# Gated convolutional cross-attention and gated SiLU feed-forward with residuals, sixteen tiles

A Trainium2 kernel in raw Bass, and a series of changes to it. Each change is traced through the code, then its result is given.

The kernel handles 16 tiles of 128 rows by 256 columns in steps numbered by k: steps -2 to 5 and 14 to 17 are unrolled, and a loop covers 6 to 13. In step k the engines normalise tile k + 2, form and split the products `kv` for tile k + 1, and convolve, halve and sum tile k into `x1`, while a pair of earlier tiles passes through the feed-forward units and `down`. TensorE multiplies float32r high and low halves into `conv` and `unit_ps`, and turns and sums float32 tiles into `turn_ps` and `out_ps`; the four together fill the eight PSUM banks. ScalarE makes the high halves, evacuates the transposed `v` and applies SiLU, VectorE and GpSimd do the elementwise work, and SyncE moves tiles through four slots of `ins`. Counting semaphores order all of it: each wait names the step, block or unit whose increment it needs, so every producer must issue the counted increments for each item, in order.

## The inputs

The reference program's inputs, by name, type and shape:

~~~text
x: float32 [16, 128, 256]
fside_S2_0: float32 [128]
ctx_2048: float32 [16, 128, 256]
g_xattn: float32 [1]
g_ffn: float32 [1]
L0_xattn_k: float32 [16, 256]
L0_ffn_gate_w: float32 [704, 256]
L0_ffn_up_w: float32 [704, 256]
L0_ffn_down_w: float32 [256, 704]
L0_ffn_gate_s: float32 [704]
L0_ffn_up_s: float32 [704]
L0_ffn_down_s: float32 [256]
~~~

## The kernel

This version passes the check below.

~~~python
from contextlib import ExitStack
import concourse.bass as bass
from concourse import mybir
B, D, L = 16, 128, 256
NH = 8
H = D // NH
INTER = 704
P = 128
MB = L // P
EPS = 1e-5
PAIRS = NH * B * NH
BANK = 512
KC = L // P
FULL = INTER // P
REST = INTER - FULL * P
NU = FULL + 1
GU = 2 * INTER
TOK = 2 * P
SLOTS = 4
PACK = 4 * L + 4
BIAS = 4 * L
WARM = 5
PAD = 2
GX, GF, GS, US = 0, 1, 2, 2 + NU
SCAL = 2 + 2 * NU
F32 = mybir.dt.float32
F32R = mybir.dt.float32r
ALU = mybir.AluOpType
ACT = mybir.ActivationFunctionType
def count(i, k, per=1, done=0):
    return i * (SLOTS * per) + (k * per + done)
def units(i, pair, done):
    return i * (2 * NU) + (pair // 2 * NU + done)
def has(i, k):
    return not isinstance(i, int) or 0 <= SLOTS * i + k < H
def need(eng, sem, value):
    if not isinstance(value, int) or value > 0:
        eng.wait_ge(sem, value)
def flamingo(nc, packed, scalars, gate_up_w, down_w, down_s, out):
    with ExitStack() as ctx:
        def sb(name, shape, dt=F32):
            return ctx.enter_context(nc.sbuf_tensor(name, shape, dt))
        def sem(name):
            return ctx.enter_context(nc.semaphore(name))
        ins = sb("ins", [P, SLOTS, PACK])
        xs = sb("xs", [P, SLOTS, L])
        x1 = sb("x1", [P, SLOTS, L])
        stats = sb("stats", [P, 2, 6])
        mv = sb("mv", [P, 2, 2])
        var_eps = sb("var_eps", [P, 2, 1])
        rstd = sb("rstd", [P, 2, 1])
        carrier = sb("carrier", [P, 2])
        minus_half = sb("minus_half", [P, 1])
        v = sb("v", [P, 2, L])
        vb = sb("vb", [P, 2, L])
        vbc = sb("vbc", [P, 2, L])
        skip = sb("skip", [P, 2, L])
        vT = sb("vT", [P, 2, MB * P])
        kv = sb("kv", [P, MB, PAIRS])
        kv_hi = sb("kv_hi", [P, 2, MB, PAIRS], F32R)
        kv_lo = sb("kv_lo", [P, 2, MB, PAIRS], F32R)
        T_hi = sb("T_hi", [P, 2, L], F32R)
        T_lo = sb("T_lo", [P, 2, L], F32R)
        z = sb("z", [P, MB, PAIRS])
        xn = sb("xn", [P, 2, L])
        xT_hi = sb("xT_hi", [P, KC, TOK], F32R)
        xT_lo = sb("xT_lo", [P, KC, TOK], F32R)
        gate = sb("gate", [P, 2, TOK])
        h = sb("h", [P, 2, TOK])
        h_hi = sb("h_hi", [P, NU, TOK], F32R)
        h_lo = sb("h_lo", [P, NU, TOK], F32R)
        res = sb("res", [P, 2, L])
        scal = sb("scal", [P, SCAL])
        tanh_g = sb("tanh_g", [P, 2])
        wgu = sb("wgu", [P, KC, GU])
        wgu_hi = sb("wgu_hi", [P, KC, GU], F32R)
        wgu_lo = sb("wgu_lo", [P, KC, GU], F32R)
        wd = sb("wd", [P, NU, L])
        wd_s = sb("wd_s", [P, L])
        wd_hi = sb("wd_hi", [P, NU, L], F32R)
        wd_lo = sb("wd_lo", [P, NU, L], F32R)
        ident = sb("ident", [P, P])
        same_b = sb("same_b", [P, P])
        conv = ctx.enter_context(nc.psum_tensor("conv", [P, MB, PAIRS], F32))
        unit_ps = ctx.enter_context(nc.psum_tensor("unit_ps", [P, 2, BANK], F32))
        turn_ps = ctx.enter_context(nc.psum_tensor("turn_ps", [P, BANK], F32))
        out_ps = ctx.enter_context(nc.psum_tensor("out_ps", [P, BANK], F32))
        in_loaded = [sem(f"in_loaded{s}") for s in range(SLOTS)]
        scal_loaded, wgu_loaded, wd_loaded = sem("scal_loaded"), sem("wgu_loaded"), sem("wd_loaded")
        first_x_loaded = sem("first_x_loaded")
        ident_ready, same_b_ready, const_step = sem("ident_ready"), sem("same_b_ready"), sem("const_step")
        tanh_ready, zero_ready = sem("tanh_ready"), sem("zero_ready")
        wgu_hi_ready, wgu_lo_ready = sem("wgu_hi_ready"), sem("wgu_lo_ready")
        wd_s_ready, wd_scaled, wd_hi_ready, wd_lo_ready = (
            sem("wd_s_ready"), sem("wd_scaled"), sem("wd_hi_ready"), sem("wd_lo_ready"))
        ln1_step, ln1_ready, half_ready = sem("ln1_step"), sem("ln1_ready"), sem("half_ready")
        v_ready, vb_ready, vbc_ready = sem("v_ready"), sem("vb_ready"), sem("vbc_ready")
        vT_done, vT_ready = sem("vT_done"), sem("vT_ready")
        skip_done, skip_ready, xs_ready = sem("skip_done"), sem("skip_ready"), sem("xs_ready")
        kv_ready, kv_hi_ready, kv_lo_ready = sem("kv_ready"), sem("kv_hi_ready"), sem("kv_lo_ready")
        T_hi_ready, T_lo_ready = sem("T_hi_ready"), sem("T_lo_ready")
        conv_done, z_ready, z_halved, mix_done, x1_ready = (
            sem("conv_done"), sem("z_ready"), [sem(f"z_halved{m}") for m in range(MB)], sem("mix_done"), sem("x1_ready"))
        ln2_step, ln2_ready = sem("ln2_step"), sem("ln2_ready")
        xn_ready, xT_done, xT_hi_ready, xT_lo_ready = (
            sem("xn_ready"), sem("xT_done"), sem("xT_hi_ready"), sem("xT_lo_ready"))
        unit_done, silu_ready = sem("unit_done"), sem("silu_ready")
        h_ready, h_hi_ready, h_lo_ready, h_rest_ready = (
            sem("h_ready"), sem("h_hi_ready"), sem("h_lo_ready"), sem("h_rest_ready"))
        down_done, res_ready = sem("down_done"), sem("res_ready")
        res_free = [sem(f"res_free{s}") for s in range(2)]
        def x_row(k):
            return ins[:, k % SLOTS, 0:L]
        def c_row(k):
            return ins[:, k % SLOTS, L:2 * L]
        def c_T(k, m):
            return ins[:, k % SLOTS, 2 * L + m * P:2 * L + (m + 1) * P]
        def T(k):
            return ins[:, k % SLOTS, 3 * L:4 * L]
        def bias(k):
            return ins[:, k % SLOTS, BIAS:BIAS + 1]
        def over_j(a):
            return a.rearrange("p (b i) -> p i b", i=NH).unsqueeze(3).broadcast_to([P, NH, B, NH])
        def over_i(a):
            return a.unsqueeze(1).broadcast_to([P, NH, P])
        def by_i(a):
            return a.rearrange("p (i n) -> p i n", i=NH)
        def by_ibj(a):
            return a.rearrange("p (i b j) -> p i b j", i=NH, b=B)
        def halve(eng, ops, i, k, m):
            if not has(i, k):
                return
            eng.wait_ge(z_ready, count(i, k, MB, m + 1))
            ops.tensor_tensor(z[:, m, 0:PAIRS // 2], z[:, m, 0:PAIRS // 2], z[:, m, PAIRS // 2:PAIRS],
                              ALU.add).then_inc(z_halved[m], 1)
        def steps(run):
            for k in range(-2, 2 + SLOTS):
                run(0, k)
            with nc.Fori(1, (H - 4) // SLOTS, engines=[run.engine]) as i:
                for k in range(2, 2 + SLOTS):
                    run(i, k)
            for k in range(H - 2, H + 2):
                run(0, k)
        block = ctx.enter_context(nc.Block())
        @block.sync
        def _(sp):
            def load(i, k):
                if not has(i, k):
                    return
                row = (i * SLOTS + k) * P
                need(sp, x1_ready, count(i, k - SLOTS, 1, 1))
                sp.dma_start(ins[:, k % SLOTS, :], packed[bass.ds(row, P), :]
                             ).then_inc(in_loaded[k % SLOTS], 16)
            def store(i, k):
                for s in range(2):
                    row = (i * SLOTS + k + s) * P
                    sp.wait_ge(res_ready, count(i, k + s, 1, 1))
                    sp.dma_start(out[bass.ds(row, P), :], res[:, s, :]).then_inc(res_free[s], 16)
            sp.dma_start(ins[:, 0, 0:L], packed[0:P, 0:L]).then_inc(first_x_loaded, 16)
            sp.dma_start(ins[:, 0, L:PACK], packed[0:P, L:PACK]).then_inc(in_loaded[0], 16)
            sp.dma_start(scal[:, :], scalars).then_inc(scal_loaded, 16)
            load(0, 1)
            load(0, 2)
            sp.dma_start(wgu[:, :, :], gate_up_w).then_inc(wgu_loaded, 16)
            load(0, 3)
            sp.wait_ge(zero_ready, 1)
            sp.dma_start(wd[:, 0:FULL, :], down_w[0:FULL * P, :].rearrange("(c p) n -> p c n", p=P)
                         ).then_inc(wd_loaded, 16)
            sp.dma_start(wd[P - REST:P, FULL, :], down_w[FULL * P:INTER, :]).then_inc(wd_loaded, 16)
            sp.dma_start(wd_s[:, :], down_s).then_inc(wd_loaded, 16)
            load(0, 4)
            load(0, 5)
            def turn(i, pair):
                load(i, pair + 6)
                load(i, pair + 7)
                store(i, pair)
            with nc.Fori(0, H // SLOTS - 2, engines=[mybir.EngineType.SP]) as i:
                turn(i, 0)
                turn(i, 2)
            for pair in range(H - 2 * SLOTS, H, 2):
                turn(0, pair)
            for s in range(2):
                sp.wait_ge(res_free[s], 16 * (H // 2 + 1))
        @block.gpsimd
        def _(pool):
            nc.gpsimd.memset(minus_half[:, :], -0.5).then_inc(half_ready, 1)
            nc.gpsimd.memset(ident[:, :], 0.0).then_inc(const_step, 1)
            nc.gpsimd.memset(same_b[:, :], 1.0).then_inc(const_step, 1)
            pool.wait_ge(const_step, 2)
            nc.gpsimd.affine_select(out=ident[:, :], in_=ident[:, :], compare_op=ALU.not_equal, fill=1.0, base=0,
                                    pattern=[[-1, P]], channel_multiplier=1).then_inc(ident_ready, 1)
            sb3 = same_b[:, :].rearrange("p (b j) -> p b j", j=NH)
            nc.gpsimd.affine_select(out=sb3, in_=sb3, compare_op=ALU.is_ge, fill=0.0, base=0,
                                    pattern=[[-NH, B], [0, NH]], channel_multiplier=1).then_inc(const_step, 1)
            pool.wait_ge(const_step, 3)
            nc.gpsimd.affine_select(out=sb3, in_=sb3, compare_op=ALU.is_ge, fill=0.0, base=NH - 1,
                                    pattern=[[NH, B], [0, NH]], channel_multiplier=-1).then_inc(same_b_ready, 1)
            def inverse_std(i, k, which, step, ready):
                if not has(i, k):
                    return
                if isinstance(i, int) and k == 0:
                    pool.wait_ge(half_ready, 1)
                pool.wait_ge(step, count(i, k, 4, 4))
                nc.gpsimd.tensor_tensor(rstd[:, which, :], var_eps[:, which, :], minus_half[:, :], ALU.pow
                                        ).then_inc(ready, 1)
            def products(i, k, m):
                if not has(i, k):
                    return
                if m == 0:
                    pool.wait_ge(vT_ready, count(i, k, 1, 1))
                need(pool, kv_lo_ready, count(i, k - 1, MB, m + 1))
                nc.gpsimd.tensor_tensor(by_ibj(kv[:, m, :]), over_j(vT[:, k % 2, m * P:(m + 1) * P]),
                                        c_T(k, m).rearrange("p (b j) -> p b j", j=NH).unsqueeze(1)
                                        .broadcast_to([P, NH, B, NH]), ALU.mult).then_inc(kv_ready, 1)
            def split_T(i, k):
                if not has(i, k):
                    return
                pool.wait_ge(T_hi_ready, count(i, k, 1, 1))
                nc.gpsimd.tensor_tensor(T_lo[:, k % 2, :], T(k), T_hi[:, k % 2, :].bitcast(F32),
                                        ALU.subtract).then_inc(T_lo_ready, 1)
            def skip_terms(i, k):
                if not has(i, k):
                    return
                pool.wait_ge(vb_ready, count(i, k, 1, 1))
                need(pool, skip_done, count(i, k - 2, 1, 1))
                nc.gpsimd.tensor_tensor(vbc[:, k % 2, :], vb[:, k % 2, :], c_row(k), ALU.mult
                                        ).then_inc(vbc_ready, 1)
            def add_skip(i, k):
                if not has(i, k):
                    return
                pool.wait_ge(skip_ready, count(i, k, 1, 1))
                need(pool, x1_ready, count(i, k - SLOTS, 1, 1))
                nc.gpsimd.tensor_tensor(xs[:, k % SLOTS, :], x_row(k), skip[:, k % 2, :], ALU.add
                                        ).then_inc(xs_ready, 1)
            def h_low(i, pair, u):
                pool.wait_ge(h_hi_ready, units(i, pair, u + 1))
                nc.gpsimd.tensor_tensor(h_lo[:, u, :], h[:, u % 2, :], h_hi[:, u, :].bitcast(F32),
                                        ALU.subtract).then_inc(h_lo_ready, 1)
            def run(i, k):
                ffn = k >= 2
                pair = k - 2 - k % 2
                once = isinstance(i, int) and k < SLOTS
                if k == -1 or k > 0 and k % 2 == 0:
                    products(i, k + 1, 0)
                inverse_std(i, k + 2, 0, ln1_step, ln1_ready)
                if k == -1:
                    split_T(0, 0)
                    products(0, 0, 1)
                    skip_terms(0, 0)
                    skip_terms(0, 1)
                    products(0, 1, 0)
                elif k >= 0 and k % 2 == 0:
                    halve(pool, nc.gpsimd, i, k, 0)
                    products(i, k + 1, 1)
                    split_T(i, k + 1)
                    if k == 0:
                        add_skip(0, 0)
                    add_skip(i, k + 1)
                    skip_terms(i, k + 2)
                    if ffn:
                        h_low(i, pair, 0)
                    products(i, k + 2, 0)
                    if ffn:
                        h_low(i, pair, 1)
                        h_low(i, pair, 2)
                elif k >= 0:
                    if ffn:
                        h_low(i, pair, 3)
                    products(i, k + 1, 1)
                    if ffn:
                        h_low(i, pair, 4)
                    skip_terms(i, k + 2)
                    add_skip(i, k + 1)
                    split_T(i, k + 1)
                inverse_std(i, k, 1, ln2_step, ln2_ready)
            run.engine = mybir.EngineType.Pool
            steps(run)
        @block.scalar
        def _(act):
            def times_bias(i, k):
                if not has(i, k):
                    return
                need(act, vbc_ready, count(i, k - 2, 1, 1))
                act.wait_ge(v_ready, count(i, k, 1, 1))
                nc.scalar.activation(vb[:, k % 2, :], v[:, k % 2, :], ACT.Copy, scale=bias(k)
                                     ).then_inc(vb_ready, 1)
            def copy_vT(i, k):
                if not has(i, k):
                    return
                act.wait_ge(vT_done, count(i, k, 1, 1))
                need(act, kv_ready, count(i, k - 2, MB, MB))
                nc.scalar.activation(vT[:, k % 2, :], turn_ps[:, 0:L], ACT.Copy).then_inc(vT_ready, 1)
            def kv_high(i, k, m):
                if not has(i, k):
                    return
                act.wait_ge(kv_ready, count(i, k, MB, m + 1))
                need(act, conv_done, count(i, k - 2, MB, MB))
                nc.scalar.activation(kv_hi[:, k % 2, m, :], kv[:, m, :], ACT.Copy).then_inc(kv_hi_ready, 1)
            def T_high(i, k):
                if not has(i, k):
                    return
                lap = 16 * (i + k // SLOTS + 1) if isinstance(i, int) else (i + (k // SLOTS + 1)) * 16
                act.wait_ge(in_loaded[k % SLOTS], lap)
                need(act, conv_done, count(i, k - 2, MB, MB))
                nc.scalar.activation(T_hi[:, k % 2, :], T(k), ACT.Copy).then_inc(T_hi_ready, 1)
            def xT_high(i, k):
                if not has(i, k):
                    return
                act.wait_ge(xT_done, count(i, k, 1, 1))
                nc.scalar.activation(xT_hi[:, :, (k % 2) * P:(k % 2 + 1) * P],
                                     turn_ps[:, 0:L].rearrange("p (c n) -> p c n", c=KC), ACT.Copy
                                     ).then_inc(xT_hi_ready, 1)
            def silu(i, pair, u):
                rows = REST if u == FULL else P
                lo = P - rows
                act.wait_ge(unit_done, units(i, pair, u + 1))
                need(act, h_ready, units(i, pair, u - 1 + PAD))
                nc.scalar.activation(gate[lo:P, u % 2, :], unit_ps[0:rows, u % 2, 0:TOK], ACT.Silu,
                                     scale=scal[0:rows, GS + u:GS + u + 1]).then_inc(silu_ready, 1)
            def h_high(i, pair, u):
                lo = P - REST if u == FULL else 0
                act.wait_ge(h_ready, units(i, pair, u + 1 + PAD))
                nc.scalar.activation(h_hi[lo:P, u, :], h[lo:P, u % 2, :], ACT.Copy).then_inc(h_hi_ready, 1)
            def gate_up_high(c):
                nc.scalar.activation(wgu_hi[:, c, :], wgu[:, c, :], ACT.Copy).then_inc(wgu_hi_ready, 1)
            def run(i, k):
                ffn = k >= 2
                pair = k - 2 - k % 2
                once = isinstance(i, int) and k < SLOTS
                if k == -2:
                    act.wait_ge(scal_loaded, 16)
                    nc.scalar.activation(tanh_g[:, :], scal[:, GX:GF + 1], ACT.Tanh).then_inc(tanh_ready, 1)
                if k % 2 == 0:
                    xT_high(i, k - 1)
                T_high(i, k + 1)
                if ffn and k % 2 == 1:
                    silu(i, pair, 4)
                kv_high(i, k + 1, 0)
                times_bias(i, k + 2)
                if ffn and k % 2 == 1:
                    h_high(i, pair, 4)
                    copy_vT(i, k + 2)
                    silu(i, pair, 5)
                    xT_high(i, k - 1)
                    h_high(i, pair, 5)
                if not ffn or k % 2 == 1:
                    kv_high(i, k + 1, 1)
                if ffn and k % 2 == 0:
                    silu(i, pair, 0)
                    copy_vT(i, k + 2)
                    h_high(i, pair, 0)
                    kv_high(i, k + 1, 1)
                    silu(i, pair, 1)
                    h_high(i, pair, 1)
                    silu(i, pair, 2)
                    h_high(i, pair, 2)
                    silu(i, pair, 3)
                    h_high(i, pair, 3)
                elif not ffn:
                    copy_vT(i, k + 2)
                    if k % 2 == 1:
                        xT_high(i, k - 1)
                if k == -1:
                    act.wait_ge(wgu_loaded, 16)
                    gate_up_high(0)
                if k == 0:
                    gate_up_high(1)
                if once and k == 2:
                    act.wait_ge(wd_scaled, 1)
                    nc.scalar.activation(wd_hi[:, :, :], wd[:, :, :], ACT.Copy).then_inc(wd_hi_ready, 1)
            run.engine = mybir.EngineType.Activation
            steps(run)
        @block.vector
        def _(dve):
            nc.vector.memset(wd[:, FULL, :], 0.0).then_inc(zero_ready, 1)
            nc.vector.memset(h_hi[0:P - REST, FULL, :].bitcast(F32), 0.0).then_inc(h_ready, 1)
            for s in range(2):
                nc.vector.memset(res[:, s, :], 0.0).then_inc(res_free[s], 16)
            nc.vector.memset(h_lo[0:P - REST, FULL, :].bitcast(F32), 0.0).then_inc(h_ready, 1)
            def statistics(i, k, which, src, step):
                nc.vector.bn_stats(stats[:, which, :], src).then_inc(step, 1)
                dve.wait_ge(step, count(i, k, 4, 1))
                nc.vector.tensor_copy(carrier[:, which:which + 1], stats[:, which, 0:1]).then_inc(step, 1)
                nc.vector.bn_aggr(mv[:, which, :], stats[:, which, :]).then_inc(step, 1)
                dve.wait_ge(step, count(i, k, 4, 3))
                nc.vector.tensor_scalar(var_eps[:, which, :], mv[:, which, 1:2], EPS, None, ALU.add
                                        ).then_inc(step, 1)
            def normalize1(i, k):
                if not has(i, k):
                    return
                dve.wait_ge(ln1_ready, count(i, k, 1, 1))
                need(dve, vT_done, count(i, k - 2, 1, 1))
                need(dve, vb_ready, count(i, k - 2, 1, 1))
                nc.vector.tensor_scalar(v[:, k % 2, :], x_row(k), mv[:, 0, 0:1], rstd[:, 0, :], ALU.subtract,
                                        ALU.mult).then_inc(v_ready, 1)
            def normalize2(i, k):
                if not has(i, k):
                    return
                dve.wait_ge(ln2_ready, count(i, k, 1, 1))
                need(dve, xT_done, count(i, k - 2, 1, 1))
                nc.vector.tensor_scalar(xn[:, k % 2, :], x1[:, k % SLOTS, :], mv[:, 1, 0:1], rstd[:, 1, :],
                                        ALU.subtract, ALU.mult).then_inc(xn_ready, 1)
            def stats1(i, k):
                if not has(i, k):
                    return
                lap = 16 * (i + k // SLOTS + 1) if isinstance(i, int) else (i + (k // SLOTS + 1)) * 16
                if isinstance(i, int) and k == 0:
                    dve.wait_ge(first_x_loaded, 16)
                else:
                    dve.wait_ge(in_loaded[k % SLOTS], lap)
                need(dve, v_ready, count(i, k - 1, 1, 1))
                statistics(i, k, 0, x_row(k), ln1_step)
            def kv_low(i, k, m):
                if not has(i, k):
                    return
                dve.wait_ge(kv_hi_ready, count(i, k, MB, m + 1))
                nc.vector.tensor_tensor(kv_lo[:, k % 2, m, :], kv[:, m, :], kv_hi[:, k % 2, m, :].bitcast(F32),
                                        ALU.subtract).then_inc(kv_lo_ready, 1)
            def times_c(i, k, m):
                if not has(i, k):
                    return
                dve.wait_ge(conv_done, count(i, k, MB, m + 1))
                need(dve, mix_done, count(i, k - 1, 1, 1))
                nc.vector.tensor_tensor(by_ibj(z[:, m, :]), by_ibj(conv[:, m, :]), over_j(c_T(k, m)),
                                        ALU.mult).then_inc(z_ready, 1)
            def skip_product(i, k):
                if not has(i, k):
                    return
                dve.wait_ge(skip_done, count(i, k, 1, 1))
                need(dve, xs_ready, count(i, k - 2, 1, 1))
                if isinstance(i, int) and k == 0:
                    dve.wait_ge(tanh_ready, 1)
                nc.vector.scalar_tensor_tensor(out=skip[:, k % 2, :], in0=turn_ps[:, 0:L], scalar=tanh_g[:, 0:1],
                                               in1=c_row(k), op0=ALU.mult, op1=ALU.mult).then_inc(skip_ready, 1)
            def residual1(i, k):
                if not has(i, k):
                    return
                dve.wait_ge(mix_done, count(i, k, 1, 1))
                dve.wait_ge(xs_ready, count(i, k, 1, 1))
                nc.vector.scalar_tensor_tensor(out=x1[:, k % SLOTS, :], in0=out_ps[:, 0:L], scalar=tanh_g[:, 0:1],
                                               in1=xs[:, k % SLOTS, :], op0=ALU.mult, op1=ALU.add
                                               ).then_inc(x1_ready, 1)
            def stats2(i, k):
                if not has(i, k):
                    return
                dve.wait_ge(x1_ready, count(i, k, 1, 1))
                need(dve, xn_ready, count(i, k - 1, 1, 1))
                statistics(i, k, 1, x1[:, k % SLOTS, :], ln2_step)
            def xT_low(i, k):
                if not has(i, k):
                    return
                dve.wait_ge(xT_hi_ready, count(i, k, 1, 1))
                sl = slice((k % 2) * P, (k % 2 + 1) * P)
                nc.vector.tensor_tensor(xT_lo[:, :, sl], turn_ps[:, 0:L].rearrange("p (c n) -> p c n", c=KC),
                                        xT_hi[:, :, sl].bitcast(F32), ALU.subtract).then_inc(xT_lo_ready, 1)
            def times_up(i, pair, u):
                lo = P - REST if u == FULL else 0
                at = 0 if u == FULL else TOK
                dve.wait_ge(silu_ready, units(i, pair, u + 1))
                if u >= 2 or isinstance(i, int):
                    need(dve, h_lo_ready, i * (2 * FULL) + (pair // 2 * FULL + max(u - 1, 0)))
                nc.vector.scalar_tensor_tensor(out=h[lo:P, u % 2, :], in0=unit_ps[lo:P, u % 2, at:at + TOK],
                                               scalar=scal[lo:P, US + u:US + u + 1], in1=gate[lo:P, u % 2, :],
                                               op0=ALU.mult, op1=ALU.mult).then_inc(h_ready, 1)
            def h_low_rest(i, pair):
                dve.wait_ge(h_hi_ready, units(i, pair, NU))
                nc.vector.tensor_tensor(h_lo[P - REST:P, FULL, :], h[P - REST:P, FULL % 2, :],
                                        h_hi[P - REST:P, FULL, :].bitcast(F32), ALU.subtract
                                        ).then_inc(h_rest_ready, 1)
            def residual2(i, pair, s):
                tile = pair + s
                dve.wait_ge(down_done, count(i, tile, 1, 1))
                dve.wait_ge(res_free[s], (i * 2 + (pair // 2 + 1)) * 16)
                nc.vector.tensor_tensor(res[:, s, :], unit_ps[:, s, 0:L], x1[:, tile % SLOTS, :], ALU.add
                                        ).then_inc(res_ready, 1)
            def gate_up_low(c):
                dve.wait_ge(wgu_hi_ready, c + 1)
                nc.vector.tensor_tensor(wgu_lo[:, c, :], wgu[:, c, :], wgu_hi[:, c, :].bitcast(F32),
                                        ALU.subtract).then_inc(wgu_lo_ready, 1)
            def scale_down():
                dve.wait_ge(wd_loaded, 3 * 16)
                dve.wait_ge(tanh_ready, 1)
                nc.vector.tensor_scalar(wd_s[:, :], wd_s[:, :], tanh_g[:, 1:2], None, ALU.mult
                                        ).then_inc(wd_s_ready, 1)
                dve.wait_ge(wd_s_ready, 1)
                nc.vector.tensor_tensor(wd[:, :, :], wd[:, :, :], wd_s[:, :].unsqueeze(1)
                                        .broadcast_to([P, NU, L]), ALU.mult).then_inc(wd_scaled, 1)
            def down_low():
                dve.wait_ge(wd_hi_ready, 1)
                nc.vector.tensor_tensor(wd_lo[:, :, :], wd[:, :, :], wd_hi[:, :, :].bitcast(F32),
                                        ALU.subtract).then_inc(wd_lo_ready, 1)
            def run(i, k):
                ffn = k >= 2
                pair = k - 2 - k % 2
                once = isinstance(i, int) and k < SLOTS
                stats1(i, k + 2)
                if k == 0:
                    skip_product(0, 0)
                times_c(i, k, 0)
                if k % 2 == 0:
                    xT_low(i, k - 1)
                if ffn and k % 2 == 1:
                    times_up(i, pair, 4)
                if k % 2 == 1:
                    halve(dve, nc.vector, i, k, 0)
                normalize1(i, k + 2)
                if not ffn or k % 2 == 0:
                    kv_low(i, k + 1, 0)
                if k == 0:
                    skip_product(0, 1)
                times_c(i, k, 1)
                if ffn and k % 2 == 0:
                    times_up(i, pair, 0)
                halve(dve, nc.vector, i, k, 1)
                if not ffn or k % 2 == 0:
                    kv_low(i, k + 1, 1)
                if k % 2 == 0:
                    if ffn:
                        times_up(i, pair, 1)
                    residual1(i, k)
                    stats2(i, k)
                    if ffn:
                        times_up(i, pair, 2)
                    if k >= 0:
                        skip_product(i, k + 2)
                    if ffn:
                        times_up(i, pair, 3)
                    normalize2(i, k)
                else:
                    if ffn:
                        times_up(i, pair, 5)
                    xT_low(i, k - 1)
                    if once and k == 1:
                        gate_up_low(0)
                    if once and k == 3:
                        down_low()
                    if ffn:
                        h_low_rest(i, pair)
                    residual1(i, k)
                    stats2(i, k)
                    if ffn:
                        kv_low(i, k + 1, 0)
                        kv_low(i, k + 1, 1)
                        residual2(i, pair, 0)
                    if k >= 0:
                        skip_product(i, k + 2)
                    normalize2(i, k)
                    if ffn:
                        residual2(i, pair, 1)
                if once and k == 1:
                    gate_up_low(1)
                if once and k == 2:
                    scale_down()
            run.engine = mybir.EngineType.DVE
            steps(run)
        @block.tensor
        def _(pe):
            def split_product(dest, w_hi, w_lo, a_hi, a_lo, first, last):
                nc.tensor.matmul(dest, w_hi, a_hi, start=first, stop=False)
                nc.tensor.matmul(dest, w_hi, a_lo, start=False, stop=False)
                return nc.tensor.matmul(dest, w_lo, a_hi, start=False, stop=last)
            def convolve(i, k, lb):
                if not has(i, k):
                    return
                if lb == 0:
                    pe.wait_ge(T_lo_ready, count(i, k, 1, 1))
                    pe.wait_ge(T_hi_ready, count(i, k, 1, 1))
                pe.wait_ge(kv_hi_ready, count(i, k, MB, lb + 1))
                pe.wait_ge(kv_lo_ready, count(i, k, MB, lb + 1))
                need(pe, z_ready, count(i, k - 1, MB, lb + 1))
                for half in range(PAIRS // BANK):
                    sl = slice(half * BANK, (half + 1) * BANK)
                    for m in range(lb + 1):
                        cols = slice((lb - m) * P, (lb - m + 1) * P)
                        last = split_product(conv[:, lb, sl], T_hi[:, k % 2, cols], T_lo[:, k % 2, cols],
                                             kv_hi[:, k % 2, m, sl], kv_lo[:, k % 2, m, sl], m == 0, m == lb)
                last.then_inc(conv_done, 1)
            def sum_heads(i, k, lb):
                if not has(i, k):
                    return
                pe.wait_ge(z_halved[lb], count(i, k, 1, 1))
                if lb == 0:
                    need(pe, x1_ready, count(i, k - 1, 1, 1))
                for n in range(NH // 2):
                    last = nc.tensor.matmul(out_ps[:, lb * P:(lb + 1) * P], z[:, lb, n * P:(n + 1) * P],
                                            ident[:, :], start=(n == 0), stop=(n == NH // 2 - 1),
                                            is_transpose=True)
                if lb == MB - 1:
                    last.then_inc(mix_done, 1)
            def turn_v(i, k):
                if not has(i, k):
                    return
                pe.wait_ge(v_ready, count(i, k, 1, 1))
                if isinstance(i, int) and k == 0:
                    pe.wait_ge(ident_ready, 1)
                if isinstance(i, int) and k == 1:
                    pe.wait_ge(vT_ready, 1)
                else:
                    need(pe, skip_ready, count(i, k - 1, 1, 1))
                if k % 2 == 0:
                    need(pe, xT_lo_ready, count(i, k - 3, 1, 1))
                for m in range(MB):
                    last = nc.tensor.transpose(turn_ps[:, m * P:(m + 1) * P], v[:, k % 2, m * P:(m + 1) * P],
                                               ident[:, :])
                last.then_inc(vT_done, 1)
            def turn_x(i, k):
                if not has(i, k):
                    return
                pe.wait_ge(xn_ready, count(i, k, 1, 1))
                if k % 2 == 1:
                    need(pe, skip_ready, min(count(i, k + 2, 1, 1), H) if isinstance(i, int)
                         else count(i, k + 2, 1, 1))
                else:
                    need(pe, vT_ready, min(count(i, k + 3, 1, 1), H) if isinstance(i, int)
                         else count(i, k + 3, 1, 1))
                for m in range(KC):
                    last = nc.tensor.transpose(turn_ps[:, m * P:(m + 1) * P], xn[:, k % 2, m * P:(m + 1) * P],
                                               ident[:, :])
                last.then_inc(xT_done, 1)
            def sum_skip(i, k):
                if not has(i, k):
                    return
                pe.wait_ge(vbc_ready, count(i, k, 1, 1))
                if isinstance(i, int) and k == 0:
                    pe.wait_ge(same_b_ready, 1)
                if isinstance(i, int) and k == 0:
                    pe.wait_ge(vT_ready, 2)
                elif isinstance(i, int) and k == 1:
                    pe.wait_ge(skip_ready, 1)
                else:
                    pe.wait_ge(vT_ready, count(i, k, 1, 1))
                if k % 2 == 1:
                    need(pe, xT_lo_ready, count(i, k - 3, 1, 1))
                nc.tensor.matmul(turn_ps[:, 0:L], same_b[:, :], vbc[:, k % 2, :], start=True, stop=True
                                 ).then_inc(skip_done, 1)
            def gate_up_chunk(dest, at, w):
                for c in range(KC):
                    last = split_product(dest, wgu_hi[:, c, at:at + w], wgu_lo[:, c, at:at + w],
                                         xT_hi[:, c, :], xT_lo[:, c, :], c == 0, c == KC - 1)
                return last
            def unit(i, pair, u):
                if u == 0:
                    pe.wait_ge(xT_hi_ready, count(i, pair + 1, 1, 1))
                    pe.wait_ge(xT_lo_ready, count(i, pair + 1, 1, 1))
                need(pe, h_ready, units(i, pair, u - 1 + PAD))
                bank = unit_ps[:, u % 2, :]
                last = gate_up_chunk(bank[:, 0:TOK], 2 * u * P, P)
                if u < FULL:
                    last = gate_up_chunk(bank[:, TOK:2 * TOK], (2 * u + 1) * P, P)
                last.then_inc(unit_done, 1)
            def down(i, pair, s, part=range(NU)):
                dest = unit_ps[:, s, 0:L]
                sl = slice(s * P, (s + 1) * P)
                if 0 in part:
                    pe.wait_ge(h_ready, units(i, pair, NU - 1 + s + PAD))
                if s == 0 and 0 in part:
                    pe.wait_ge(wd_hi_ready, 1)
                    pe.wait_ge(wd_lo_ready, 1)
                for u in part:
                    if s == 0 and u in (0, FULL - 1, FULL):
                        done = FULL - 1 if u == 0 else u + 1
                        pe.wait_ge(h_hi_ready, units(i, pair, done))
                        if u < FULL:
                            pe.wait_ge(h_lo_ready, i * (2 * FULL) + (pair // 2 * FULL + done))
                        else:
                            pe.wait_ge(h_rest_ready, i * 2 + (pair // 2 + 1))
                    nc.tensor.matmul(dest, h_hi[:, u, sl], wd_hi[:, u, :], start=(u == 0), stop=False)
                    nc.tensor.matmul(dest, h_hi[:, u, sl], wd_lo[:, u, :], start=False, stop=False)
                    last = nc.tensor.matmul(dest, h_lo[:, u, sl], wd_hi[:, u, :], start=False, stop=(u == NU - 1))
                if NU - 1 in part:
                    last.then_inc(down_done, 1)
            def keep_warm():
                for n in range(WARM):
                    nc.tensor.matmul(out_ps[:, 0:P], ident[:, :], ident[:, :], start=True, stop=True)
            def run(i, k):
                ffn = k >= 2
                pair = k - 2 - k % 2
                once = isinstance(i, int) and k < SLOTS
                convolve(i, k, 0)
                if k == 0:
                    sum_skip(0, 0)
                if k % 2 == 0:
                    turn_x(i, k - 1)
                if ffn and k % 2 == 1:
                    unit(i, pair, 4)
                convolve(i, k, 1)
                if k == 0:
                    sum_skip(0, 1)
                if once and k == 2:
                    pe.wait_ge(wgu_hi_ready, KC)
                    pe.wait_ge(wgu_lo_ready, KC)
                if ffn and k % 2 == 0:
                    unit(i, pair, 0)
                sum_heads(i, k, 0)
                turn_v(i, k + 2)
                if k < 0:
                    keep_warm()
                if k % 2 == 0:
                    if ffn:
                        unit(i, pair, 1)
                    sum_heads(i, k, 1)
                    if ffn:
                        unit(i, pair, 2)
                    if k >= 0:
                        sum_skip(i, k + 2)
                    if ffn:
                        unit(i, pair, 3)
                else:
                    if ffn:
                        unit(i, pair, 5)
                    turn_x(i, k - 1)
                    if ffn:
                        down(i, pair, 0, range(FULL - 1))
                    sum_heads(i, k, 1)
                    if ffn:
                        down(i, pair, 0, range(FULL - 1, NU))
                    if k >= 0:
                        sum_skip(i, k + 2)
                    if ffn:
                        down(i, pair, 1)
            run.engine = mybir.EngineType.PE
            steps(run)
def kernel(**inputs):
    import numpy as np
    import concourse.bacc as bacc
    from concourse.bass_utils import run_bass_kernel_spmd
    def tiles(a):
        return a.reshape(B, H, NH, L).transpose(1, 0, 2, 3).reshape(H, P, L)
    x, c = tiles(np.asarray(inputs["x"])), tiles(np.asarray(inputs["ctx_2048"]))
    cT = c.reshape(H, P, MB, P).transpose(0, 3, 2, 1).reshape(H, P, L)
    bias = np.broadcast_to(np.asarray(inputs["fside_S2_0"]).reshape(H, 1, NH), (H, B, NH)).reshape(H, P, 1)
    k_padded = np.concatenate([np.zeros((H, P - 1), np.float32), np.asarray(inputs["L0_xattn_k"])], axis=1)
    toeplitz = np.stack([k_padded[:, P - 1 - m:P - 1 - m + L] for m in range(P)], axis=1)
    packed = np.concatenate([x, c, cT, toeplitz, bias, np.zeros((H, P, PACK - BIAS - 1), np.float32)], axis=2).reshape(H * P, PACK)
    def columns(s, low):
        a = np.zeros((P, NU), np.float32)
        a[:, :FULL] = s[:FULL * P].reshape(FULL, P).T
        a[low:low + REST, FULL] = s[FULL * P:]
        return a
    gates = np.concatenate([np.asarray(inputs["g_xattn"]), np.asarray(inputs["g_ffn"])])
    scalars = np.concatenate([np.broadcast_to(gates, (P, 2)),
                              columns(np.asarray(inputs["L0_ffn_gate_s"]), 0),
                              columns(np.asarray(inputs["L0_ffn_up_s"]), P - REST)], axis=1)
    gw, uw = np.asarray(inputs["L0_ffn_gate_w"]), np.asarray(inputs["L0_ffn_up_w"])
    rows = []
    for u in range(NU):
        rows += [gw[u * P:(u + 1) * P], uw[u * P:(u + 1) * P]]
    gate_up = np.concatenate(rows).T.reshape(KC, P, GU).transpose(1, 0, 2)
    down = np.asarray(inputs["L0_ffn_down_w"]).T
    down_s = np.broadcast_to(np.asarray(inputs["L0_ffn_down_s"]), (P, L))
    arrays, args = {}, []
    nc = bacc.Bacc("TRN2", target_bir_lowering=False, num_devices=1)
    for name, a in (("packed", packed), ("scalars", scalars),
                    ("gate_up", gate_up), ("down", down), ("down_s", down_s)):
        arrays[name] = np.ascontiguousarray(a)
        args.append(nc.dram_tensor(name, arrays[name].shape, F32, kind="ExternalInput").ap())
    args.append(nc.dram_tensor("out", (H * P, L), F32, kind="ExternalOutput").ap())
    flamingo(nc, *args)
    r = run_bass_kernel_spmd(nc, [arrays], core_ids=[0])
    y = r.results[0]["out"]
    return y.reshape(H, B, NH, L).transpose(1, 0, 2, 3).reshape(B, D, L)
~~~

## The check

Each version is built for the chip and then run in the instruction-level simulator with its race detector on. The run must end, and the outputs must be finite and agree with the reference within bounds. A version can fail by a data race (a PSUM bank conflict among them), a semaphore race, a deadlock, NaN or inf, wrong values, a read of memory that it has not written, or a refusal by the build. The simulator fills memory that was never written with NaN and refuses most reads of bytes that still belong to an earlier tile.

## Change 1, to the kernel above

~~~diff
--- before.py
+++ after.py
@@ -669,8 +669,8 @@
                     last = nc.tensor.matmul(dest, h_lo[:, u, sl], wd_hi[:, u, :], start=False, stop=(u == NU - 1))
                 if NU - 1 in part:
                     last.then_inc(down_done, 1)
-            def keep_warm():
-                for n in range(WARM):
+            def keep_warm(n):
+                for _ in range(n):
                     nc.tensor.matmul(out_ps[:, 0:P], ident[:, :], ident[:, :], start=True, stop=True)
             def run(i, k):
                 ffn = k >= 2
@@ -683,18 +683,21 @@
                     turn_x(i, k - 1)
                 if ffn and k % 2 == 1:
                     unit(i, pair, 4)
+                if k == H + 1:
+                    unit(0, pair, 5)
+                    for part in (range(0, 3), range(3, 4), range(4, 5), range(5, NU)):
+                        for s in range(2):
+                            down(0, pair, s, part)
+                    return
                 convolve(i, k, 1)
                 if k == 0:
                     sum_skip(0, 1)
-                if once and k == 2:
-                    pe.wait_ge(wgu_hi_ready, KC)
-                    pe.wait_ge(wgu_lo_ready, KC)
                 if ffn and k % 2 == 0:
                     unit(i, pair, 0)
                 sum_heads(i, k, 0)
                 turn_v(i, k + 2)
                 if k < 0:
-                    keep_warm()
+                    keep_warm(8 if k == -2 else 2)
                 if k % 2 == 0:
                     if ffn:
                         unit(i, pair, 1)
~~~

The change gives keep_warm a count, drops the PE engine's waits on wgu_hi_ready and wgu_lo_ready, and in the last step interleaves both down products by parts before returning. Two things are to be checked: whether every read of wgu_hi and wgu_lo by unit is ordered after their writes, and whether each part of down follows the h_ready, h_hi_ready and h_lo_ready counts it needs.

`gate_up_low(1)` is VectorE's last operation of step 1 and starts only after `wgu_hi_ready` reaches 2, so both chunks of `wgu_hi` are complete by then. The first reader, `unit(0, 0, 0)` at k = 2, waits for `xT_lo_ready` 2. That increment belongs to `xT_low(0, 1)`, and between it and `gate_up_low(1)` stand four operations of `stats1(0, 4)` and a `times_c`. The Trainium skill's PSUM page calls VectorE's queue strict FIFO, so the increment covers `wgu_lo` and `wgu_hi`.

At k = 17, pair is 14 and `unit(0, pair, 5)` precedes the parts. The first parts wait for `h_ready` 49 (unit 4 has left bank 0) and 50 (unit 5 has left bank 1). In each part s = 0 goes first, and its waits at u = 0, 4 and 5 ask `h_hi_ready` 46, 47, 48, `h_lo_ready` 39, 40 and `h_rest_ready` 8, which also cover s = 1.

The two open sums lie in different 2 KiB banks, so neither `start` clears the other's bits. `range(5, NU)` increments `down_done` once per tile. Apart from `unit` and `down`, issued above it, the calls skipped by `return` name tiles 16, 17 and 19, which `has` rejects.

Verdict: it passes the check.

Result: the version passed the check.

## Change 2, to the kernel above

~~~diff
--- before.py
+++ after.py
@@ -240,9 +240,12 @@
                 ffn = k >= 2
                 pair = k - 2 - k % 2
                 once = isinstance(i, int) and k < SLOTS
-                if k == -1 or k > 0 and k % 2 == 0:
+                if k != 1:
                     products(i, k + 1, 0)
                 inverse_std(i, k + 2, 0, ln1_step, ln1_ready)
+                halve(pool, nc.gpsimd, i, k, 0)
+                if ffn and k % 2 == 1:
+                    h_low(i, pair, 3)
                 if k == -1:
                     split_T(0, 0)
                     products(0, 0, 1)
~~~

The change widens the condition on the first products call in GpSimd's run and adds, ahead of the branches, a halve of block 0 and an h_low of unit 3. Two things are to be checked: whether each products call is issued once per k and m, as kv_ready's counts assume, and whether z[:, 0, :] is halved exactly once per step across GpSimd and VectorE.

At k = -1 the branch still ends with `products(0, 1, 0)`. At k = 0 the condition `if k != 1:` holds, so `products(i, k + 1, 0)` issues the same call again. Both write all 1024 columns of `kv[:, 0, :]`, and both wait for `vT_ready` 2 and `kv_lo_ready` 1, values that the first call has already passed. No wait therefore makes the second write follow the completion of the first, and the pair is an unordered write after write on `kv`.

By the Trainium skill's GPSIMD page each core keeps to its own 16 partitions and takes instructions in turn, and the values are equal, so the overlap alone would not harm a chip. The extra increment would: `kv_ready` reaches 4 with the duplicate, and `kv_high(0, 1, 1)` waits for 4 before reading block 1.

`z[:, 0, :]` is halved twice at k = 0, by the new line and by the even branch, both on `z_ready` 1; at odd k VectorE repeats GpSimd's halve. These faults stand behind the duplicate product in GpSimd's queue, so the race on `kv` is met first.

Verdict: it fails with a data race.

Result: the version failed with a data race.

~~~text
RaceCondition: Single-core race (core 0)
WRITE(kv) without proper synchronization with prior op WRITE(kv) which is Pool instruction #19, but this WRITE is only synchronized with Pool instructions through #16.
Prior Instruction I-208 :  PL TensorTensor wait:S[kv_lo_ready]>=1 out=[dt.float32@kv_set:[[2048, 128], [1, 1024]]] in=[dt.float32@vT_set+256:[[512, 128], [1, 8], [8, 16], [0, 8]], dt.float32@ins_set+1540:[[4112, 128], [0, 8], [1, 128]]] op=AluOpType.mult  update:S[kv_ready]++1
Current Instruction I-211 :  PL TensorTensor wait:S[kv_lo_ready]>=1 out=[dt.float32@kv_set:[[2048, 128], [1, 1024]]] in=[dt.float32@vT_set+256:[[512, 128], [1, 8], [8, 16], [0, 8]], dt.float32@ins_set+1540:[[4112, 128], [0, 8], [1, 128]]] op=AluOpType.mult  update:S[kv_ready]++1
~~~

## Change 3, to the kernel above

~~~diff
--- before.py
+++ after.py
@@ -240,7 +240,7 @@
                 ffn = k >= 2
                 pair = k - 2 - k % 2
                 once = isinstance(i, int) and k < SLOTS
-                if k == -1 or k > 0 and k % 2 == 0:
+                if k % 2 == 0 and k != 0:
                     products(i, k + 1, 0)
                 inverse_std(i, k + 2, 0, ln1_step, ln1_ready)
                 if k == -1:
~~~

The change alters the condition on the first products call in GpSimd's run, so that it is made at even k other than 0. Two things are to be checked: whether products runs once for every k and m, in the order that kv_high assumes when it waits on kv_ready, and whether each products call with m == 1 reads vT only after a wait on vT_ready covers it.

The new condition is true at k = -2, where the call names tile -1 and `has` rejects it, and false at k = -1. `products(0, 0, 0)` is therefore issued nowhere. GpSimd's first product is `products(0, 0, 1)`; its `need` value is count(0, -1, 2, 2) = -2 + 2 = 0, so it does not wait on `kv_lo_ready`. It writes `kv[:, 1, :]` and raises `kv_ready` to 1.

ScalarE's `kv_high(0, 0, 0)` waits for `kv_ready` 1, which that increment satisfies, and reads `kv[:, 0, :]`. The next call that writes block 0 is `products(0, 1, 0)`, which waits for `kv_lo_ready` 1; that comes from `kv_low(0, 0, 0)`, which waits on this same `kv_high`. So no instruction has written block 0 when it is read.

The `vT` reads hold. Before `products(0, 0, 1)`, `split_T(0, 0)` waited for `T_hi_ready` 1, and `T_high(0, 0)` stands behind `copy_vT(0, 0)` on ScalarE, whose queue the Trainium skill's PSUM page calls strict FIFO. Each later m = 1 call follows the m = 0 call of its tile. What remains is a read of unwritten `kv`.

Verdict: it reads memory that it has not written, or goes out of bounds.

Result: the version read memory that it had not written, or went out of bounds.

~~~text
RuntimeError: Attempt to read data for sbuf tensor kv (id: 20) accessed memory that's uninitialized
~~~
